# A change to a kernel

A Trainium2 kernel in raw Bass. Each change is traced through the code before it is run; then its result is given, and at the end why.

## The inputs

From the reference program:

~~~python
kernel_name = 'mk_prb_d2_jaxref_r8_587b2d'
~~~

The reference program's inputs, by name, type and shape:

~~~text
L0_attn_query: float32 [4, 1024, 128]
L0_attn_key: float32 [4, 256, 128]
L0_attn_value: float32 [4, 256, 128]
L0_attn_in_proj_weight: float32 [384, 128]
L0_attn_out_proj_weight: float32 [128, 128]
L0_ffn_w_gate: float32 [352, 128]
L0_ffn_w_up: float32 [352, 128]
L0_ffn_w_down: float32 [128, 352]
L1_attn_Wq: float32 [128, 128]
L1_attn_Wk: float32 [128, 128]
L1_attn_Wv: float32 [128, 128]
L1_attn_Wo: float32 [128, 128]
L1_attn_bo: float32 [128]
L1_attn_Wconv: float32 [128, 128, 3]
L1_ffn_gate_w: float32 [128, 8]
L1_ffn_bias: float32 [8]
L1_ffn_up_w: float32 [8, 128, 512]
L1_ffn_up_b: float32 [8, 512]
L1_ffn_down_w: float32 [8, 512, 128]
L1_ffn_down_b: float32 [8, 128]
L1_ffn_sw_up: float32 [128, 512]
L1_ffn_sb_up: float32 [512]
L1_ffn_sw_down: float32 [512, 128]
L1_ffn_sb_down: float32 [128]
~~~

## The kernel

This version passes the check below. Parts that the changes do not touch are left out, as marked.

~~~python
from contextlib import ExitStack
import concourse.bass as bass
from concourse import mybir
ALU = mybir.AluOpType
ACT = mybir.ActivationFunctionType
F32 = mybir.dt.float32
BF16 = mybir.dt.bfloat16
I32 = mybir.dt.int32
U32 = mybir.dt.uint32
AX = mybir.AxisListType
P = 128
B, T, E = 4, 1024, 128
H, D = 16, 8
TILES = B * T // P
CHUNK = 512
CHUNKS = B * T // CHUNK
CT = CHUNK // P
INNER = 352
FPB = 16
STRIDE = 3
KEYS1 = 1 + (T - STRIDE) // STRIDE + 1
EXPERTS, HID = 8, 512
HT = HID // P
GH = 4
GROUPS = H // GH
PARTS = 3
PROWS = 6 * D
KROWS = 2 * PROWS
VW = 32
EPS = 1e-5
LOW0 = -1e30
LOW1 = -1e9
EXPONENT = 0x7F800000
MAGIC = 1.5 * 2.0 ** 22
START = 1
TUNING = [(8, 2800, 600, 1500, 1000), (10, 2800, 600, 2400, 1000)]
FIXED = 48
COUNTS = {
    "project": """
# ... lines 40 to 46 stand in the diff
    "between": """
        o_staged o_turned ot_copied projected x_added stats_done moment_steps root_steps xn_ready
        xn_turned xnt_copied xnt_saved q_projected q_copied split_steps q_stored logits_done conv_done
        conv_copied k_projected k_copied v_projected v_copied k_stored router_steps sigmoid_done
        conv_split""",
    "experts": """
        x_staged o_staged up_done gelu_done down_done expert_done o_turned ot_copied projected
        bias_steps part_added expert_added res_steps res_ready out_stored""",
}
COUNTS["attention0"] = COUNTS["attention1"] = COUNTS.pop("attention")
def prime(sp, semaphores):
    for semaphore in semaphores.values():
# ... lines 59 to 62 left out
def fp4_scales(eng, x, amax, scale, inverse, step, base):
    eng.tensor_reduce(amax, x, AX.X, ALU.max, apply_absolute_value=True).then_inc(step, 1)
    eng.wait_ge(step, base + 1)
    eng.tensor_scalar(scale, amax, 1.0 / 6.0, 1e-12, ALU.mult, ALU.max).then_inc(step, 1)
    eng.wait_ge(step, base + 2)
    eng.reciprocal(amax, scale).then_inc(step, 1)
# ... lines 69 to 71 left out
def fp4_round(eng, x, v, m, scale, inverse, out, step, base, out_free=None):
# ... lines 73 to 82 left out
    eng.tensor_tensor(v, v, m, ALU.subtract).then_inc(step, 1)
# ... lines 84 to 86 left out
    return eng.tensor_tensor(out, v, scale.unsqueeze(2).broadcast_to(wide), ALU.mult)
def prepare_weights(nc, io, sb):
    with ExitStack() as ctx:
        def tmp(name, shape, dt=F32):
            return ctx.enter_context(nc.sbuf_tensor(name, shape, dt))
        def sem(name):
            return ctx.enter_context(nc.semaphore(name))
        NB = (6 * P + INNER) // FPB
        wn = tmp("wn", [P, NB, FPB])
        wv = tmp("wv", [P, NB, FPB])
        wm = tmp("wm", [P, NB, FPB])
        wam = tmp("wam", [P, NB])
        wsc = tmp("wsc", [P, NB])
# ... lines 100 to 106 stand in the diff
        operands_set = sem("operands_set")
        flat = wn[:, :, :].rearrange("p a b -> p (a b)")
        FULL = INNER // P * P
        REST = INNER - FULL
        block = ctx.enter_context(nc.Block())
        @block.sync
        def _(sp):
            for counts in sb["counts"].values():
                prime(sp, counts)
# ... lines 116 to 122 stand in the diff
                    rows = min(P, INNER - t * P)
                    sp.dma_start(flat[0:rows, (3 * n + t) * P:(3 * n + t + 1) * P],
                                 w[t * P:t * P + rows, :]).then_inc(w_in, 16)
            sp.dma_start(flat[:, 6 * P:6 * P + INNER], io["w_down"]).then_inc(w_in, 16)
            sp.dma_start(sb["wqkv"][:, :], io["wqkv"]).then_inc(qkv_in, 16)
            loads = [(sb["wout"][:, :], io["wout"]),
                     (sb["wq1"][:, :], io["wq1"]), (sb["wk1"][:, :], io["wk1"]), (sb["wv1"][:, :], io["wv1"]),
                     (sb["wo1"][:, :], io["wo1"]), (sb["wconv"][:, :, :], io["wconv"]),
                     (sb["gw"][:, :], io["gate_w"]), (sb["gbias"][:, :], io["gate_bias"]),
# ... lines 132 to 141 left out
            sp.wait_ge(qkv_in, 16)
        @block.gpsimd
        def _(pool):
# ... lines 145 to 155 left out
            for name in ("ident", "identb"):
                pool.affine_select(out=sb[name][:, :], in_=sb[name][:, :], compare_op=ALU.not_equal, fill=1.0,
                                   base=0, pattern=[[-1, P]], channel_multiplier=1).then_inc(shaped, 1)
            pool.affine_select(out=sb["mask_s0"][:, :], in_=sb["mask_s0"][:, :], compare_op=ALU.is_ge, fill=LOW0,
                               base=0, pattern=[[-1, P]], channel_multiplier=1).then_inc(shaped, 1)
            pool.affine_select(out=sb["mask_t0"][:, :], in_=sb["mask_t0"][:, :], compare_op=ALU.is_ge, fill=LOW0,
                               base=0, pattern=[[1, P]], channel_multiplier=-1).then_inc(shaped, 1)
            for r in range(STRIDE):
                m = sb["mask_s1"][:, r, :]
                pool.affine_select(out=m, in_=m, compare_op=ALU.is_ge, fill=LOW1, base=r,
                                   pattern=[[-STRIDE, m.shape[1]]], channel_multiplier=1).then_inc(shaped, 1)
            m = sb["mask_t1"][:, :]
            pool.affine_select(out=m, in_=m, compare_op=ALU.is_ge, fill=LOW1, base=0,
                               pattern=[[1, m.shape[1]]], channel_multiplier=-STRIDE).then_inc(shaped, 1)
# ... lines 170 to 188 stand in the diff
            dve.wait_ge(w_in, 16 * 7)
            fp4_scales(dve, wn[:, :, :], wam[:, :], wsc[:, :], winv[:, :], w_step, 0)
            fp4_round(dve, wn[:, :, :], wv[:, :, :], wm[:, :, :], wsc[:, :], winv[:, :], wn[:, :, :],
                      w_step, 4).then_inc(w_step, 1)
        @block.tensor
        def _(pe):
            pe.wait_ge(shaped, 2)
            pe.wait_ge(w_step, 10)
# ... lines 197 to 207 left out
        def _(act):
            act.wait_ge(w_turned, 1)
            act.activation(sb["wg"][:, :], gt[0][:, 0:INNER], ACT.Copy).then_inc(w_copied, 1)
            act.wait_ge(w_turned, 2)
            act.activation(sb["wu"][:, :], gt[1][:, 0:INNER], ACT.Copy).then_inc(w_copied, 1)
            act.wait_ge(w_turned, 3)
            act.activation(sb["wd"][:, 0:2, :], gt[2][:, 0:FULL].rearrange("p (t n) -> p t n", n=P),
                           ACT.Copy).then_inc(w_copied, 1)
            act.activation(sb["wd"][0:REST, 2, :], gt[2][0:REST, FULL:FULL + P], ACT.Copy).then_inc(w_copied, 1)
def moments(dve, stats, mean, var, tmp, step, base):
    n_half = P // 2
    dve.tensor_tensor(mean, stats[:, :, 1], stats[:, :, 4], ALU.add).then_inc(step, 1)
    dve.tensor_tensor(tmp, stats[:, :, 1], stats[:, :, 4], ALU.subtract).then_inc(step, 1)
# ... lines 221 to 226 left out
def split_parts(pool, x, rest, parts, step, base, passed):
    pool.tensor_scalar(parts[:, 0, :], x, 1.0, 0.0, ALU.mult, ALU.add).then_inc(step, 1)
    pool.wait_ge(step, base + 1)
    pool.tensor_tensor(rest, x, parts[:, 0, :], ALU.subtract).then_inc(step, 1)
    wait_apart(pool, step, base + 2, passed)
    pool.tensor_scalar(parts[:, 1, :], rest, 1.0, 0.0, ALU.mult, ALU.add).then_inc(step, 1)
    pool.wait_ge(step, base + 3)
    pool.tensor_tensor(parts[:, 2, :], rest, parts[:, 1, :], ALU.subtract).then_inc(step, 1)
K_ROW_PARTS = (0, 0, 0, 1, 1, 2)
Q_ROW_PARTS = ((0, 3), (3, 2), (5, 1))
LOADS = 2 * (len(Q_ROW_PARTS) + 1)
Q_STORES, K_STORES = 16 * PARTS, 16 * len(K_ROW_PARTS)
def store_parts(sp, where, rows, parts, first, count, stored):
    for row, part in enumerate(rows):
        dst = where[:, row, :, :, bass.ds(first, count)].rearrange("g d a t -> g (d a) t")
        sp.dma_start(dst, parts[:, part, :]).then_inc(stored, 16)
def load_operands(sp, sb, dram, layer, keys, b, g):
    loaded = sb["loaded"][layer][g]
    for odd in range(2):
        r0 = PROWS * odd
        for product, n in Q_ROW_PARTS:
            src = dram[f"q{layer}"][2 * g + odd, 0:n, :, :, bass.ds(b * T, T)].rearrange("n d a t -> (n d) a t")
            sp.dma_start(sb["qp"][g][r0 + product * D:r0 + (product + n) * D, odd:GH:2, 0:T], src).then_inc(loaded, 16)
        src = dram[f"k{layer}"][2 * g + odd, :, :, :, bass.ds(b * keys, keys)].rearrange("n d a t -> (n d) a t")
        sp.dma_start(sb["kp"][g][r0:r0 + PROWS, :, 0:keys], src).then_inc(loaded, 16)
def normalise_project(nc, sb, dram):
    with ExitStack() as ctx:
        def tmp(name, shape, dt=F32):
            return ctx.enter_context(nc.sbuf_tensor(name, shape, dt))
        def bank(name):
            return ctx.enter_context(nc.psum_tensor(name, [P, 512], F32))
        NB = CHUNK // FPB
        xn, xv, xm, xq = (tmp(n, [P, CHUNK]) for n in ("n_xn", "n_v", "n_m", "n_xq"))
        am, sc, inv = (tmp(n, [P, NB]) for n in ("n_am", "n_sc", "n_inv"))
# ... lines 261 to 267 stand in the diff
        blocks = lambda a: a[:, :].rearrange("p (a b) -> p a b", b=FPB)
        X = sb["x"]
        block = ctx.enter_context(nc.Block())
        @block.vector
        def _(dve):
            with dve.Fori(0, CHUNKS) as n:
                dve.wait_ge(s["xn_turned"], START + n)
                for t in range(CT):
                    dve.tensor_scalar(xn[:, t * P:(t + 1) * P], X[:, bass.ds(n * CT + t, 1), :],
                                      sb["mean"][:, bass.ds(n * CT + t, 1)], sb["rstd"][:, bass.ds(n * CT + t, 1)],
                                      ALU.subtract, ALU.mult).then_inc(s["xn_ready"], 1)
                dve.wait_ge(s["xn_ready"], START + (n + 1) * CT)
                fp4_scales(dve, blocks(xn), am[:, :], sc[:, :], inv[:, :], s["xq_steps"], START + n * 10)
                fp4_round(dve, blocks(xn), blocks(xv), blocks(xm), sc[:, :], inv[:, :], blocks(xq),
# ... lines 282 to 306 stand in the diff
        def _(pe):
            def turn_xn(n):
                pe.wait_ge(s["xn_ready"], START + (n + 1) * CT)
                pe.wait_ge(s["xnt_copied"], START + n)
                for t in range(CT):
                    last = pe.transpose(p_xn[:, t * P:(t + 1) * P], xn[:, t * P:(t + 1) * P], sb["ident"][:, :])
                last.then_inc(s["xn_turned"], 1)
            def turn_xq(n):
                pe.wait_ge(s["xq_steps"], START + (n + 1) * 10)
                pe.wait_ge(s["xqt_copied"], START + n)
                for t in range(CT):
                    last = pe.transpose(p_xq[:, t * P:(t + 1) * P], xq[:, t * P:(t + 1) * P], sb["ident"][:, :])
                last.then_inc(s["xq_turned"], 1)
            def project(n):
                pe.wait_ge(s["xnt_copied"], START + n + 1)
                for i, done in enumerate(("q_projected", "k_projected")):
                    pe.wait_ge(s["heads_done"], START + 2 * n)
                    pe.matmul(p_qk[i][:, :], sb["wqkv"][:, i * E:(i + 1) * E], xnt[:, :],
                              start=True, stop=True).then_inc(s[done], 1)
                pe.wait_ge(s["v_copied"], START + n)
                for t in range(CT):
                    last = pe.matmul(p_v[:, t * P:(t + 1) * P], xnt[:, t * P:(t + 1) * P],
                                     sb["wqkv"][:, 2 * E:3 * E], start=True, stop=True)
                last.then_inc(s["v_projected"], 1)
            turn_xn(0)
            project(0)
            with pe.Fori(1, CHUNKS) as n:
                turn_xn(n)
                turn_xq(n - 1)
                project(n)
            turn_xq(CHUNKS - 1)
        @block.scalar
        def _(act):
            def copy_xn(n):
                act.wait_ge(s["xn_turned"], START + n + 1)
                act.wait_ge(s["v_projected"], START + n)
                act.activation(xnt[:, :], p_xn[:, :], ACT.Copy).then_inc(s["xnt_copied"], 1)
            def copy_xq(n):
# ... lines 345 to 371 stand in the diff
        def tmp(name, shape, dt=F32):
            return ctx.enter_context(nc.sbuf_tensor(name, shape, dt))
        def bank(name):
            return ctx.enter_context(nc.psum_tensor(name, [P, 512], F32))
        NB = INNER // FPB
        REST = INNER % P
        PAIRS = TILES // 2
        xs = tmp("f_xs", [P, 2 * P])
        act_gate = tmp("f_silu", [P, 2 * INNER])
# ... lines 381 to 384 left out
        p_up = [bank(f"f_pu{i}") for i in range(2)]
        p_turn = [bank(f"f_pt{i}") for i in range(2)]
        p_down = bank("f_pd")
        s = sb["counts"]["ffn"]
        HS = 2 + 4 + 6
        flat = lambda a: a[:, :, :].rearrange("p a b -> p (a b)")
        block = ctx.enter_context(nc.Block())
        @block.sync
# ... lines 393 to 404 stand in the diff
                pe.wait_ge(s["x_staged"], START + i + 1)
                for u in range(2):
                    if not first:
                        pe.wait_ge(s["silu_done"], START + 2 * (i - 1) + u + 1)
                        pe.wait_ge(s["hidden_steps"], START + HS * (i - 1) + u + 1)
                    pe.matmul(p_gate[u][:, 0:INNER], xs[:, u * P:(u + 1) * P], sb["wg"][:, :], start=True, stop=True)
                    pe.matmul(p_up[u][:, 0:INNER], xs[:, u * P:(u + 1) * P], sb["wu"][:, :], start=True, stop=True)\
                        .then_inc(s["gate_up_done"], 1)
            def turn(i):
                pe.wait_ge(s["hidden_steps"], START + (i + 1) * HS)
                pe.wait_ge(s["hqt_copied"], START + 4 * i)
                for u in range(2):
# ... lines 417 to 420 left out
                    last.then_inc(s["hq_turned"], 1)
            def down(i):
                pe.wait_ge(s["y_added"], START + i)
                for u in range(2):
                    pe.wait_ge(s["hqt_copied"], START + 4 * i + 2 * u + 2)
                    for k in range(3):
                        rows = min(P, INNER - k * P)
                        last = pe.matmul(p_down[:, u * P:(u + 1) * P], hqt[0:rows, u, k, :], sb["wd"][0:rows, k, :],
                                         start=(k == 0), stop=(k == 2))
                last.then_inc(s["down_done"], 1)
            gate_up(0, first=True)
            gate_up(1)
            with pe.Fori(1, PAIRS - 1) as i:
# ... lines 434 to 436 left out
            for i in (PAIRS - 2, PAIRS - 1):
# ... lines 438 to 440 left out
        def _(act):
            def silu(i, first=False):
                for u in range(2):
                    act.wait_ge(s["gate_up_done"], START + 2 * i + u + 1)
                    if not first:
                        act.wait_ge(s["hidden_steps"], START + HS * (i - 1) + u + 1)
                    act.activation(act_gate[:, u * INNER:(u + 1) * INNER], p_gate[u][:, 0:INNER], ACT.Silu)\
                        .then_inc(s["silu_done"], 1)
            def copy(i):
                act.wait_ge(s["down_done"], START + i)
                for u in range(2):
                    act.wait_ge(s["hq_turned"], START + 2 * i + u + 1)
                    act.activation(hqt[:, u, 0:2, :], p_turn[u][:, 0:2 * P].rearrange("p (k n) -> p k n", n=P),
                                   ACT.Copy).then_inc(s["hqt_copied"], 1)
                    act.activation(hqt[0:REST, u, 2, :], p_turn[u][0:REST, 2 * P:3 * P], ACT.Copy)\
                        .then_inc(s["hqt_copied"], 1)
            silu(0, first=True)
            silu(1)
            with act.Fori(1, PAIRS - 1) as i:
                copy(i - 1)
                silu(i + 1)
            copy(PAIRS - 2)
            copy(PAIRS - 1)
        @block.vector
        def _(dve):
            step = s["hidden_steps"]
            def add(i):
                dve.wait_ge(s["down_done"], START + i + 1)
                xt = sb["x"][:, bass.ds(2 * i, 2), :]
                dve.tensor_tensor(xt, xt, p_down[:, 0:2 * P].rearrange("p (a e) -> p a e", e=E), ALU.add)\
                    .then_inc(s["y_added"], 1)
            def hidden(i, with_add=True):
                base = START + HS * i
                for u in range(2):
                    dve.wait_ge(s["silu_done"], START + 2 * i + u + 1)
# ... lines 476 to 481 left out
                fp4_round(dve, h[:, :, :], hv[:, :, :], hm[:, :, :], sc[:, :], inv[:, :], hq[:, :, :],
                          step, base + 6, (s["hq_turned"], START + 2 * i)).then_inc(step, 1)
            hidden(0, with_add=False)
            hidden(1, with_add=False)
            with dve.Fori(2, PAIRS) as i:
                hidden(i)
            add(PAIRS - 2)
            add(PAIRS - 1)
class Geometry:
    def __init__(self, layer):
        self.layer = layer
        self.keys = T if layer == 0 else KEYS1
        self.key_tiles = -(-self.keys // P)
        self.fills, self.steps = [], []
        for qt in range(T // P):
            if layer == 0:
                lead, width = (CHUNK if qt >= CT else 0), P * (qt % CT + 1)
                if lead:
                    for j in range(GH):
                        self.fills.append(dict(heads=[j], qt=qt, k0=0, width=CHUNK, mask=None, partial=True))
                mask_w, mask_r = P, 0
            else:
                lead, width = 0, (P * qt + P - 1) // STRIDE + 1
                mask_w, mask_r = width - P * qt // STRIDE, P * qt % STRIDE
            per = 4 if width <= 128 else 2 if width <= 256 else 1
            for j in range(0, GH, per):
                self.fills.append(dict(heads=list(range(j, j + per)), qt=qt, k0=lead, width=width,
                                       mask=(mask_r, mask_w), partial=False))
        for c in range(T // CHUNK):
            last_key = (c + 1) * CHUNK - 1 if layer == 0 else ((c + 1) * CHUNK - 1) // STRIDE
            reach = P if layer == 0 else P * STRIDE
            for kt in range(last_key // P + 1):
                first_q = kt * reach - c * CHUNK
                off = max(0, first_q)
                end = min(CHUNK, first_q + reach)
                mask = (off - first_q, end - off) if end > off else None
                self.steps.append(dict(c=c, kt=kt, rows=min(P, self.keys - kt * P), off=off, mask=mask,
# ... lines 519 to 522 left out
    def pair_cost(self, st):
        return 2 * (CHUNK - st["off"] + FIXED + (st["mask"][1] + FIXED if st["mask"] else 0))
    def halves(self, st):
        return [(st["off"], CHUNK)] if st["off"] >= CHUNK // 2 else [(st["off"], CHUNK // 2), (CHUNK // 2, CHUNK)]
    def batch_schedule(self, first, last):
# ... lines 528 to 532 left out
        def put(cost, *entry):
            nonlocal now
            out.append((now, entry))
            now += cost
        def weigh(before, half):
# ... lines 538 to 540 left out
            if half < len(halves):
                put(4 * (halves[half][1] - halves[half][0] + FIXED), "weigh", g, n, half)
                if st["last"] and half == len(halves) - 1:
                    put(0, "end", g, st["c"], 0)
                    out.append((now + self.out_time, ("turn_out", g, st["c"], 0)))
                    out.append((now + self.out_time + self.scale_time, ("scale_out", g, st["c"], 0)))
        before = None
        for g in range(GROUPS):
            starts.append(now)
            for n, st in enumerate(self.steps):
                for pair in range(2):
                    put(self.pair_cost(st), "pair", g, n, pair)
                    if before:
                        weigh(before, pair)
                before = (g, n)
            put(0, "next_load", g, 0, 0)
        starts.append(now)
        for half in range(2):
            weigh(before, half)
        length = now / GROUPS
        cost = [len(f["heads"]) * f["width"] + FIXED for f in self.fills]
        for g in range(1, GROUPS if last else GROUPS + 2):
            for k in range(self.F):
                if (g == 1 and k < self.lead) or (g == GROUPS + 1 and k >= self.lead):
                    continue
                at = starts[g - 1] + length * (sum(cost[:k]) - sum(cost[:self.lead])) / sum(cost)
                out.append((at, ("fill", g, k, 0)))
                if k == self.F - 1:
                    out.append((at + 1, ("tail", g, 0, 0)))
                    out.append((at + self.tail_time, ("turn_max", g, 0, 0)))
                    out.append((at + self.tail_time + self.copy_time, ("copy_max", g, 0, 0)))
        return [e for _, e in sorted(out, key=lambda x: x[0])]
def attention(nc, sb, dram, layer):
# ... lines 574 to 576 left out
    mask_s = [sb["mask_s0"][:, :]] if layer == 0 else [sb["mask_s1"][:, r, :] for r in range(STRIDE)]
    mask_t = sb[f"mask_t{layer}"]
    with ExitStack() as ctx:
        def tmp(name, shape, dt=F32):
            return ctx.enter_context(nc.sbuf_tensor(f"a{layer}_{name}", shape, dt))
        def sem(name):
            return ctx.enter_context(nc.semaphore(f"a{layer}_{name}"))
        RING = 3
        probs = [tmp(f"probs{i}", [P, GH, CHUNK]) for i in range(RING)]
        tops = [tmp(f"tops{i}", [P, GH, T // P]) for i in range(2)]
        tops_lead = [tmp(f"tops_lead{i}", [P, GH, T // P - CT]) for i in range(2)]
        top_rest = tmp("top_rest", [P, GH, T // P])
        top_parts = tmp("top_parts", [P, PARTS, GH, T // P], BF16)
        top_rows = tmp("top_rows", [PARTS * GH * (T // P), P], BF16)
        o_raw = tmp("o_raw", [P, CHUNK])
# ... lines 592 to 598 left out
        def batches(eng, body):
            with eng.Fori(0, B - 1) as b:
                body(b, geo.batch_schedule(False, False), False)
            body(B - 1, geo.batch_schedule(False, True), True)
        @block.sync
        def _(sp):
            def run(b, schedule, last):
                for what, g, k, part in schedule:
                    n = b * GROUPS + g
                    if what == "copy_max":
                        sp.wait_ge(s["maxima_copied"], START + n + 1)
                        sp.dma_start(sb["qp"][g % GROUPS][KROWS:KROWS + PARTS, :, :].rearrange("r j t -> r (j t)"),
                                     top_rows[:, :]).then_inc(s["maxima_stored"], 16)
                    if what == "next_load" and not last:
                        sp.wait_ge(s["scores_t_ready"], START + 2 * S * (n + 1))
                        load_operands(sp, sb, dram, layer, geo.keys, b + 1, g)
# ... lines 615 to 617 left out
        def _(pool):
            def stage(b, g):
                n = b * GROUPS + g
                kt, full = geo.key_tiles, geo.keys // P
                f0 = g % GROUPS * GH * D
                v0 = (b if isinstance(g, int) and g < GROUPS else b + 1) * kt
                dst = sb["vh"][g % 2]
                last = pool.tensor_copy(dst[:, 0:full, :, 0:D],
                                        v_all[:, bass.ds(v0, full), f0:f0 + GH * D]
                                        .rearrange("p k (j d) -> p k j d", d=D))
                if full < kt:
                    last.then_inc(s["v_staged"], 1)
                    rows = geo.keys - full * P
                    last = pool.tensor_copy(dst[0:rows, full, :, 0:D],
                                            v_all[0:rows, bass.ds(v0 + full, 1), f0:f0 + GH * D]
                                            .rearrange("p k (j d) -> p (k j) d", d=D))
                last.then_inc(s["v_staged"], 1)
            stage(0, 0)
            stage(0, 1)
            def run(b, schedule, last):
                for g in range(GROUPS):
                    if last and g >= GROUPS - 2:
                        continue
                    pool.wait_ge(s["pv_done"], START + S * (b * GROUPS + g + 1))
                    stage(b, g + 2)
# ... lines 643 to 645 left out
        def _(pe):
            def fill(b, g, k):
                f, slot = geo.fills[k], g % GROUPS
                at = (b * GROUPS + g) * F + k
                if k == 0:
                    pe.wait_ge(sb["loaded"][layer][slot], 16 * LOADS * (b + g // GROUPS + 1))
                if not (isinstance(b, int) and g == 0 and k < 2):
# ... lines 653 to 660 left out
                for i, j in enumerate(f["heads"]):
                    last = pe.matmul(bank[:, i * room:i * room + w],
                                     sb["qp"][slot][0:KROWS, j, f["qt"] * P:(f["qt"] + 1) * P],
                                     sb["kp"][slot][0:KROWS, j // 2, f["k0"]:f["k0"] + w],
                                     start=not f["mask"], stop=True, skip_group_check=True)
                last.then_inc(s["scores_ready"], 1)
            def pair(b, g, k, half, local):
                st, slot = geo.steps[k], g
                n = b * GROUPS + g
                if k == 0 and half == 0:
                    pe.wait_ge(s["maxima_stored"], START + 16 * (n + 1))
                pe.wait_ge(s["exp_done"], START + 2 * (b * GROUPS * S + local) + half - (1 if local or half else 0))
                off = st["off"]
                for i in range(2):
                    out = p_st[half][0:st["rows"], i, :]
                    if st["mask"]:
                        m0, mw = st["mask"]
                        pe.matmul(out[:, off:off + mw], sb["identb"][:, 0:st["rows"]], mask_t[:, m0:m0 + mw],
                                  start=True, stop=False, skip_group_check=True)
                for i in range(2):
                    last = pe.matmul(p_st[half][0:st["rows"], i, off:CHUNK],
                                     sb["kp"][slot][0:KROWS + PARTS, half, st["kt"] * P:st["kt"] * P + st["rows"]],
                                     sb["qp"][slot][0:KROWS + PARTS, 2 * half + i,
                                                    st["c"] * CHUNK + off:(st["c"] + 1) * CHUNK],
                                     start=not st["mask"], stop=True, skip_group_check=True)
                last.then_inc(s["scores_t_ready"], 1)
            def weigh(b, g, k, half, local):
                st = geo.steps[k]
                n = b * GROUPS + g
                if half == 0:
# ... lines 691 to 694 left out
                    pe.wait_ge(s["exp_done"], START + 2 * (b * GROUPS * S + local + 1))
                halves = geo.halves(st)
                c0, c1 = halves[half]
                for j in range(GH):
                    last = pe.matmul(p_o[VW * j:VW * (j + 1), c0:c1], sb["vh"][g % 2][0:st["rows"], st["kt"], j, :],
                                     probs[local % RING][0:st["rows"], j, c0:c1],
# ... lines 701 to 704 left out
            def run(b, schedule, last):
                turned, outs = 1, 0
                for what, g, k, part in schedule:
                    n = b * GROUPS + g
                    if what == "fill":
                        fill(b, g, k)
                    if what == "pair":
                        pair(b, g, k, part, g * S + k)
                    if what == "weigh":
                        weigh(b, g, k, part, g * S + k)
                    if what == "turn_max":
                        pe.wait_ge(s["split_steps"], START + geo.split * (n + 1))
                        pe.wait_ge(s["o_done"], START + b * 2 * GROUPS + outs)
# ... lines 718 to 721 left out
                    if what == "turn_out":
                        pe.wait_ge(s["o_copied"], START + 2 * n + k + 1)
                        pe.wait_ge(s["maxima_copied"], START + b * GROUPS + turned)
# ... lines 725 to 742 left out
        def _(act):
            def run(b, schedule, last):
                for what, g, k, part in schedule:
                    n = b * GROUPS + g
                    if what == "copy_max":
                        act.wait_ge(s["maxima_turned"], START + n + 1)
                        act.wait_ge(s["maxima_stored"], START + 16 * n)
                        act.activation(top_rows[:, :], p_turn[0:top_rows.shape[0], 0:P // 2].bitcast(BF16), ACT.Copy)\
                            .then_inc(s["maxima_copied"], 1)
                    if what == "pair":
                        st, local = geo.steps[k], g * S + k
                        if part == 0:
                            act.wait_ge(s["pv_done"], START + b * GROUPS * S + max(0, local - RING + 1))
                        act.wait_ge(s["scores_t_ready"], START + 2 * (b * GROUPS * S + local) + part + 1)
                        act.activation(probs[local % RING][0:st["rows"], 2 * part:2 * part + 2, st["off"]:CHUNK],
                                       p_st[part][0:st["rows"], :, st["off"]:CHUNK], ACT.Exp)\
                            .then_inc(s["exp_done"], 1)
                    if what == "end":
                        act.wait_ge(s["pv_done"], START + S * n + 1 + max(
                            i for i, st in enumerate(geo.steps) if st["c"] == k))
                        act.wait_ge(s["o_turned"], START + 2 * n + k)
                        act.activation(o_raw[:, :], p_o[:, :], ACT.Copy).then_inc(s["o_copied"], 1)
# ... lines 765 to 767 left out
        def _(dve):
            def fill(b, g, k):
                f = geo.fills[k]
                w, nh, h0 = f["width"], len(f["heads"]), f["heads"][0]
                dve.wait_ge(s["scores_ready"], START + (b * GROUPS + g) * F + k + 1)
# ... lines 773 to 776 left out
            def tail(b, g):
                n = b * GROUPS + g
# ... lines 779 to 781 left out
                if layer == 0:
                    later = top[:, :, CT:T // P]
# ... lines 784 to 790 left out
                dve.scalar_tensor_tensor(top_rest[:, :, :], top[:, :, :], -1.0, top_parts[:, 0, :, :],
                                         ALU.mult, ALU.subtract).then_inc(s["split_steps"], 1)
# ... lines 793 to 795 left out
                dve.tensor_tensor(top_parts[:, 2, :, :], top_rest[:, :, :], top_parts[:, 1, :, :], ALU.subtract)\
                    .then_inc(s["split_steps"], 1)
            def run(b, schedule, last):
                for what, g, k, part in schedule:
                    n = b * GROUPS + g
# ... lines 801 to 804 left out
                    if what == "scale_out":
# ... lines 806 to 809 left out
                        out = sb["o"][:, bass.ds(b * (T // P) + k * CT, CT), g * GH * D:(g + 1) * GH * D]
# ... lines 811 to 815 left out
def between_layers(nc, sb, dram):
    BT = T // P
    KT = -(-KEYS1 // P)
    with ExitStack() as ctx:
        def tmp(name, shape, dt=F32):
            return ctx.enter_context(nc.sbuf_tensor("b_" + name, shape, dt))
        def bank(name):
            return ctx.enter_context(nc.psum_tensor("b_" + name, [P, 512], F32))
        o_st, o_t, xn = tmp("o_st", [P, CHUNK]), tmp("o_t", [P, CHUNK]), tmp("xn", [P, CHUNK])
        xnt = tmp("xnt", [P, T])
        kct, kf, qf, rest = tmp("kct", [P, KEYS1]), tmp("kf", [P, KEYS1]), tmp("qf", [P, CHUNK]), tmp("rest", [P, CHUNK])
        q_parts = [tmp(f"q_parts{i}", [P, PARTS, CHUNK], BF16) for i in range(2)]
        k_parts = tmp("k_parts", [P, PARTS, KEYS1], BF16)
# ... lines 829 to 831 left out
        top, where = tmp("top", [P, BT, 8]), tmp("where", [P, BT, 8], U32)
# ... lines 833 to 840 left out
        def run(eng, chunk, batch=None):
            with eng.Fori(0, B - 1) as b:
# ... lines 843 to 846 left out
            chunk(CHUNKS - 1, CHUNKS - 2, B - 1, 0)
            chunk(None, CHUNKS - 1, B - 1, 1)
            if batch:
                batch(B - 1)
        @block.gpsimd
        def _(pool):
# ... lines 853 to 859 left out
            def chunk(following, n, b, c, more=False):
# ... lines 861 to 863 left out
                wait_apart(pool, s["q_stored"], START + Q_STORES * (2 * b), sb["passed"])
                split_parts(pool, qf[:, :], rest[:, :], q_parts[c][:, :, :], s["split_steps"], START + 4 * n,
                            sb["passed"])
                pool.wait_ge(s["split_steps"], START + 4 * n + 4)
            def batch(b):
                pool.wait_ge(s["k_copied"], START + b + 1)
                wait_apart(pool, s["k_stored"], START + K_STORES * b, sb["passed"])
# ... lines 871 to 876 left out
        def _(sp):
# ... lines 878 to 885 left out
            sp.wait_ge(s["q_stored"], START + Q_STORES * 2)
            sp.wait_ge(s["k_stored"], START + K_STORES)
# ... lines 888 to 891 left out
            sp.wait_ge(s["q_stored"], START + Q_STORES * CHUNKS)
            sp.wait_ge(s["k_stored"], START + K_STORES * B)
        @block.tensor
        def _(pe):
# ... lines 896 to 901 left out
            def project(n):
                pe.wait_ge(s["ot_copied"], START + n + 1)
                pe.wait_ge(s["x_added"], START + n)
                for t in range(CT):
                    last = pe.matmul(p_y[:, t * P:(t + 1) * P], o_t[:, t * P:(t + 1) * P], sb["wout"][:, :],
                                     start=True, stop=True)
                last.then_inc(s["projected"], 1)
# ... lines 909 to 928 left out
            def batch(b):
# ... lines 930 to 938 left out
                pe.wait_ge(s["v_copied"], START + 2 * b)
                for t in range(KT):
                    rows = min(P, KEYS1 - t * P)
# ... lines 942 to 948 left out
        def _(act):
            def copy_o(n):
                act.wait_ge(s["o_turned"], START + n + 1)
                act.wait_ge(s["projected"], START + n)
                act.activation(o_t[:, :], p_t[:, :], ACT.Copy).then_inc(s["ot_copied"], 1)
            def chunk(following, n, b, c, more=False):
# ... lines 955 to 961 left out
                act.activation(xnt[:, c * CHUNK:(c + 1) * CHUNK], p_xn[:, :], ACT.Copy).then_inc(s["xnt_copied"], 1)
                act.wait_ge(s["q_projected"], START + n + 1)
                act.wait_ge(s["split_steps"], START + 4 * n)
                act.activation(qf[:, :], p_q[:, :], ACT.Copy, scale=D ** -0.5).then_inc(s["q_copied"], 1)
            def batch(b):
                act.wait_ge(s["conv_done"], START + b + 1)
                act.activation(kct[:, 1:KEYS1], p_c[:, 0:KEYS1 - 1], ACT.Copy).then_inc(s["conv_copied"], 1)
                act.wait_ge(s["xnt_copied"], START + 2 * b + 2)
                act.activation(kct[:, 0:1], xnt[:, 0:1], ACT.Copy).then_inc(s["conv_copied"], 1)
                act.wait_ge(s["k_projected"], START + b + 1)
                act.wait_ge(s["conv_split"], START + 4 * b)
                act.activation(kf[:, :], p_k[:, 0:KEYS1], ACT.Copy).then_inc(s["k_copied"], 1)
                act.wait_ge(s["v_projected"], START + b + 1)
                full = KEYS1 // P
                act.activation(sb["v1"][:, bass.ds(b * KT, full), :],
                               p_v[:, 0:full * P].rearrange("p (t f) -> p t f", f=P), ACT.Copy)\
                    .then_inc(s["v_copied"], 1)
                rows = KEYS1 - full * P
                act.activation(sb["v1"][0:rows, bass.ds(b * KT + full, 1), :],
                               p_v[0:rows, full * P:(full + 1) * P].rearrange("p (t f) -> p t f", f=P), ACT.Copy)\
                    .then_inc(s["v_copied"], 1)
# ... lines 983 to 987 left out
        def _(dve):
# ... lines 989 to 992 left out
            def save(n, c):
                dve.wait_ge(s["xnt_copied"], START + n + 1)
                dve.tensor_copy(sb["big"][:, bass.ds(n * CHUNK, CHUNK)],
                                xnt[:, c * CHUNK:(c + 1) * CHUNK]).then_inc(s["xnt_saved"], 1)
            def normalise(n, beside):
                tiles = bass.ds(n * CT, CT)
# ... lines 999 to 1025 left out
            def batch(b):
# ... lines 1027 to 1035 left out
                for t in range(BT):
                    dve.max_index(where[:, t, :], top[:, t, :], sig[:, t, :]).then_inc(step, 1)
                at = base + 1 + 2 * BT
                dve.wait_ge(step, START + at)
                dve.tensor_copy(where_f[:, :, :], where[:, :, 0:2]).then_inc(step, 1)
# ... lines 1041 to 1060 left out
def experts(nc, sb, out):
    ALL = EXPERTS + 1
    UPS = ALL * HT
    with ExitStack() as ctx:
        def tmp(name, shape, dt=F32):
            return ctx.enter_context(nc.sbuf_tensor("e_" + name, shape, dt))
        def bank(name):
            return ctx.enter_context(nc.psum_tensor("e_" + name, [P, 512], F32))
# ... lines 1069 to 1083 left out
        def _(pool):
            def stage_x(n, par):
                pool.tensor_copy(xc[par][:, :], sb["big"][:, bass.ds(n * CHUNK, CHUNK)]).then_inc(s["x_staged"], 1)
# ... lines 1087 to 1093 left out
            with pool.Fori(1, CHUNKS // 2) as i:
                for par in range(2):
                    pool.wait_ge(s["up_done"], START + UPS * (2 * i + par - 1))
# ... lines 1097 to 1099 left out
        def _(pe):
            def chunk(n, par):
                for k in range(UPS + BEHIND):
                    if k < UPS:
                        e, h = k // HT, k % HT
                        if k == 0:
                            pe.wait_ge(s["x_staged"], START + n + 1)
# ... lines 1107 to 1109 left out
                    if k >= BEHIND:
# ... lines 1111 to 1118 left out
                        last.then_inc(s["down_done"], 1)
# ... lines 1120 to 1138 left out
        def _(act):
            with act.Fori(0, CHUNKS) as n:
                for k in range(UPS):
                    act.wait_ge(s["up_done"], START + UPS * n + k + 1)
                    act.wait_ge(s["down_done"], START + UPS * n + max(0, k - HR + 1))
                    act.activation(hidden[k % HR][:, :], p_up[k % UR][:, :], ACT.Gelu,
                                   bias=sb["upb"][:, k // HT, k % HT:k % HT + 1]).then_inc(s["gelu_done"], 1)
                    if k == HT + 1:
                        act.wait_ge(s["o_turned"], START + n + 1)
                        act.wait_ge(s["projected"], START + n)
                        act.activation(o_t[:, :], p_t[:, :], ACT.Copy).then_inc(s["ot_copied"], 1)
        @block.vector
        def _(dve):
            with dve.Fori(0, CHUNKS) as n:
# ... lines 1153 to 1163 left out
                for e in range(ALL):
                    dve.wait_ge(s["down_done"], START + UPS * n + HT * (e + 1))
# ... lines 1166 to 1192 left out
        def _(sp):
# ... lines 1194 to 1196 left out
            sp.wait_ge(s["out_stored"], START + 16 * CHUNKS)
def build(nc, io, out):
    with ExitStack() as ctx:
        sb = {}
# ... lines 1201 to 1207 left out
        sb["qp"] = [ctx.enter_context(nc.sbuf_tensor(f"qp{i}", [KROWS + PARTS, GH, T], BF16)) for i in range(GROUPS)]
        sb["kp"] = [ctx.enter_context(nc.sbuf_tensor(f"kp{i}", [KROWS + PARTS, GH // 2, T], BF16)) for i in range(GROUPS)]
# ... lines 1210 to 1229 left out
        sb["counts"] = {stage: {n: ctx.enter_context(nc.semaphore(f"{stage}_{n}")) for n in names.split()}
                        for stage, names in COUNTS.items()}
        sb["loaded"] = [[ctx.enter_context(nc.semaphore(f"loaded{layer}_{g}")) for g in range(GROUPS)]
# ... lines 1233 to 1236 left out
        dram = {f"{name}{layer}": nc.dram_tensor(f"{name}{layer}_parts", [2 * GROUPS, rows, D, 2, B * n], BF16,
# ... lines 1238 to 1247 left out
def kernel(**inputs):
# ... lines 1249 to 1252 left out
    rows = lambda v: np.ascontiguousarray(np.broadcast_to(v, (P,) + v.shape))
# ... lines 1254 to 1277 left out
~~~

## The check

Each version is built for the chip and then run in the instruction-level simulator with its race detector on. The run must end, and the outputs must be finite and agree with the reference within bounds. A version can fail by a data race, a semaphore race, a deadlock, NaN or inf, wrong values, a read of memory that it has not written, or a refusal by the build. The simulator fills memory that was never written with NaN and refuses most reads of bytes that still belong to an earlier tile.

## Change 1, to the kernel above

~~~diff
--- before.py
+++ after.py
@@ -40,7 +40,7 @@
         xn_ready xq_steps xn_turned xnt_copied q_projected k_projected v_projected xq_turned xqt_copied
         qk_copied heads_done rests_done middles_done tails_done v_copied q_stored k_stored""",
     "ffn": """
-        x_staged gate_up_done silu_done hidden_steps hq_turned hqt_copied down_done y_added""",
+        operand_cleared x_staged gate_up_done silu_done hidden_steps hq_turned hqt_copied down_done y_added""",
     "attention": """
         scores_ready maxima_done split_steps maxima_turned maxima_copied maxima_stored scores_t_ready
         exp_done pv_done v_staged o_copied o_turned inverse_done o_done""",
@@ -100,7 +100,7 @@
         winv = tmp("winv", [P, NB])
         gt = [ctx.enter_context(nc.psum_tensor(f"wt_psum{i}", [P, 512], F32)) for i in range(3)]
         stats, var, mtmp = tmp("n_stats", [P, TILES, 6]), tmp("n_var", [P, TILES]), tmp("n_tmp", [P, TILES])
-        w_zero, w_in, x_in, qkv_in = sem("w_zero"), sem("w_in"), sem("x_in"), sem("qkv_in")
+        w_zero, w_in, x_in, qkv_in = sem("w_zero"), sem("w_in"), [sem(f"x_in{b}") for b in range(B)], sem("qkv_in")
         stats_done, moment_steps, root_steps = sem("stats_done"), sem("moment_steps"), sem("root_steps")
         built, shaped, w_step, w_turned, w_copied = (
             sem("built"), sem("shaped"), sem("w_step"), sem("w_turned"), sem("w_copied"))
@@ -116,7 +116,7 @@
             x_view = io["x"].rearrange("b (g p) e -> p (b g) e", p=P)
             for b in range(B):
                 tiles = slice(b * T // P, (b + 1) * T // P)
-                sp.dma_start(sb["x"][:, tiles, :], x_view[:, tiles, :]).then_inc(x_in, 16)
+                sp.dma_start(sb["x"][:, tiles, :], x_view[:, tiles, :]).then_inc(x_in[b], 16)
             sp.wait_ge(w_zero, 1)
             for n, w in enumerate((io["w_gate"], io["w_up"])):
                 for t in range(3):
@@ -170,19 +170,20 @@
             for n in range(2):
                 pool.memset(sb["vh"][n][:, :, :, D:D + 1], 1.0).then_inc(shaped, 1)
             pool.tensor_copy(sb["iota8"][:, :], sb["iota8i"][:, :]).then_inc(shaped, 1)
+            pool.wait_ge(shaped, 4 + STRIDE + 1 + 2 + 1)
+            for s in range(GROUPS):
+                pool.memset(sb["kp"][s][KROWS:KROWS + PARTS, :, :], 1.0).then_inc(operands_set, 1)
+                pool.wait_ge(operands_set, s + 1)
             pool.wait_ge(moment_steps, 6)
             pool.tensor_scalar(var[:, :], var[:, :], 1.0, EPS, ALU.mult, ALU.add).then_inc(root_steps, 1)
             pool.wait_ge(root_steps, 1)
             pool.tensor_tensor(sb["rstd"][:, :], var[:, :], sb["minus_half"][:, 0:TILES], ALU.pow).then_inc(root_steps, 1)
-            for s in range(GROUPS):
-                pool.memset(sb["qp"][s][0:KROWS, :, :], 0.0).then_inc(operands_set, 1)
         @block.vector
         def _(dve):
             dve.memset(flat, 0.0).then_inc(w_zero, 1)
-            for s in range(GROUPS):
-                dve.memset(sb["kp"][s][KROWS:KROWS + PARTS, :, :], 1.0).then_inc(operands_set, 1)
-            dve.wait_ge(x_in, 16 * B)
             for g in range(TILES):
+                if g % (T // P) == 0:
+                    dve.wait_ge(x_in[g // (T // P)], 16)
                 dve.bn_stats(stats[:, g, :], sb["x"][:, g, :]).then_inc(stats_done, 1)
             dve.wait_ge(stats_done, TILES)
             moments(dve, stats, sb["mean"][:, :], var[:, :], mtmp[:, :], moment_steps, 0)
@@ -261,7 +262,10 @@
         xnt = tmp("n_xnt", [P, CHUNK])
         qk = [tmp(f"n_qk{i}", [P, CHUNK]) for i in range(2)]
         rest = [tmp(f"n_rest{i}", [P, CHUNK]) for i in range(2)]
-        parts = [tmp(f"n_parts{i}", [P, PARTS, CHUNK], BF16) for i in range(2)]
+        parts = [[tmp(f"n_parts{i}", [P, PARTS, CHUNK], BF16) for i in range(2)]]
+        spare = sb["o"][:, :, :].rearrange("p a e -> p (a e)").bitcast(BF16)
+        parts.append([spare[:, i * PARTS * CHUNK:(i + 1) * PARTS * CHUNK].rearrange("p (r t) -> p r t", r=PARTS)
+                      for i in range(2)])
         p_xn, p_xq, p_v = bank("n_pxn"), bank("n_pxq"), bank("n_pv")
         p_qk = [bank("n_pq"), bank("n_pk")]
         s = sb["counts"]["project"]
@@ -282,25 +286,30 @@
                           s["xq_steps"], START + n * 10 + 4, (s["xq_turned"], START + n)).then_inc(s["xq_steps"], 1)
         @block.gpsimd
         def _(pool):
-            with pool.Fori(0, CHUNKS) as n:
-                for i in range(2):
-                    pool.wait_ge(s["qk_copied"], START + 2 * n + i + 1)
-                    pool.wait_ge(s["heads_done"], START + 2 * n + i + 1)
-                    pool.tensor_tensor(rest[i][:, :], qk[i][:, :], parts[i][:, 0, :], ALU.subtract)\
-                        .then_inc(s["rests_done"], 1)
-                for i in range(2):
-                    pool.wait_ge(s["rests_done"], START + 2 * n + i + 1)
-                    pool.wait_ge(s["middles_done"], START + 2 * n + i + 1)
-                    pool.tensor_tensor(parts[i][:, 2, :], rest[i][:, :], parts[i][:, 1, :], ALU.subtract)\
-                        .then_inc(s["tails_done"], 1)
+            with pool.Fori(0, CHUNKS // 2) as pair:
+                for par in range(2):
+                    n = 2 * pair + par
+                    for i in range(2):
+                        pool.wait_ge(s["qk_copied"], START + 2 * n + i + 1)
+                        pool.wait_ge(s["heads_done"], START + 2 * n + i + 1)
+                        pool.wait_ge(s["tails_done"], START + 2 * n)
+                        pool.tensor_tensor(rest[i][:, :], qk[i][:, :], parts[par][i][:, 0, :], ALU.subtract)\
+                            .then_inc(s["rests_done"], 1)
+                    for i in range(2):
+                        pool.wait_ge(s["rests_done"], START + 2 * n + i + 1)
+                        pool.wait_ge(s["middles_done"], START + 2 * n + i + 1)
+                        pool.tensor_tensor(parts[par][i][:, 2, :], rest[i][:, :], parts[par][i][:, 1, :], ALU.subtract)\
+                            .then_inc(s["tails_done"], 1)
         @block.sync
         def _(sp):
-            with sp.Fori(0, CHUNKS) as n:
-                for i, (where, rows, stored) in enumerate((("q0", range(PARTS), "q_stored"),
-                                                           ("k0", K_ROW_PARTS, "k_stored"))):
-                    sp.wait_ge(s["middles_done"], START + 2 * n + i + 1)
-                    sp.wait_ge(s["tails_done"], START + 2 * n + i + 1)
-                    store_parts(sp, dram[where], rows, parts[i], n * CHUNK, CHUNK, s[stored])
+            with sp.Fori(0, CHUNKS // 2) as pair:
+                for par in range(2):
+                    n = 2 * pair + par
+                    for i, (where, rows, stored) in enumerate((("q0", range(PARTS), "q_stored"),
+                                                               ("k0", K_ROW_PARTS, "k_stored"))):
+                        sp.wait_ge(s["middles_done"], START + 2 * n + i + 1)
+                        sp.wait_ge(s["tails_done"], START + 2 * n + i + 1)
+                        store_parts(sp, dram[where], rows, parts[par][i], n * CHUNK, CHUNK, s[stored])
             sp.wait_ge(s["q_stored"], START + Q_STORES * CHUNKS)
             sp.wait_ge(s["k_stored"], START + K_STORES * CHUNKS)
         @block.tensor
@@ -345,27 +354,33 @@
                 act.wait_ge(s["xq_turned"], START + n + 1)
                 act.activation(sb["big"][:, bass.ds(n * CHUNK, CHUNK)], p_xq[:, :], ACT.Copy)\
                     .then_inc(s["xqt_copied"], 1)
-            def project(n):
+            def project(n, par):
                 for i, (done, stored, count, scale) in enumerate((("q_projected", "q_stored", Q_STORES, D ** -0.5),
                                                                   ("k_projected", "k_stored", K_STORES, 1.0))):
                     act.wait_ge(s[done], START + n + 1)
                     act.wait_ge(s["rests_done"], START + 2 * n)
                     act.activation(qk[i][:, :], p_qk[i][:, :], ACT.Copy, scale=scale).then_inc(s["qk_copied"], 1)
-                    act.wait_ge(s[stored], START + count * n)
-                    act.activation(parts[i][:, 0, :], p_qk[i][:, :], ACT.Copy, scale=scale)\
+                    if not (isinstance(n, int) and n == 0):
+                        act.wait_ge(s[stored], START + count * (n - 1))
+                    act.activation(parts[par][i][:, 0, :], p_qk[i][:, :], ACT.Copy, scale=scale)\
                         .then_inc(s["heads_done"], 1)
                 act.wait_ge(s["v_projected"], START + n + 1)
                 act.activation(sb["v0"][:, bass.ds(n * CT, CT), :],
                                p_v[:, :].rearrange("p (t f) -> p t f", f=P), ACT.Copy).then_inc(s["v_copied"], 1)
                 for i in range(2):
                     act.wait_ge(s["rests_done"], START + 2 * n + i + 1)
-                    act.activation(parts[i][:, 1, :], rest[i][:, :], ACT.Copy).then_inc(s["middles_done"], 1)
+                    act.activation(parts[par][i][:, 1, :], rest[i][:, :], ACT.Copy).then_inc(s["middles_done"], 1)
             copy_xn(0)
-            project(0)
-            with act.Fori(1, CHUNKS) as n:
-                copy_xn(n)
-                copy_xq(n - 1)
-                project(n)
+            project(0, 0)
+            copy_xn(1)
+            copy_xq(0)
+            project(1, 1)
+            with act.Fori(1, CHUNKS // 2) as pair:
+                for par in range(2):
+                    n = 2 * pair + par
+                    copy_xn(n)
+                    copy_xq(n - 1)
+                    project(n, par)
             copy_xq(CHUNKS - 1)
 def quantised_ffn(nc, sb, dram):
     with ExitStack() as ctx:
@@ -393,12 +408,18 @@
         def _(sp):
             sp.wait_ge(sb["later_in"], 16 * sb["later_loads"])
             for g in range(GROUPS):
+                sp.wait_ge(s["operand_cleared"], START + g + 1)
                 load_operands(sp, sb, dram, 0, T, 0, g)
         @block.gpsimd
         def _(pool):
-            with pool.Fori(0, PAIRS) as i:
+            def stage(i):
                 pool.wait_ge(s["gate_up_done"], START + 2 * i)
                 pool.tensor_copy(xs[:, :], sb["big"][:, bass.ds(i * 2 * P, 2 * P)]).then_inc(s["x_staged"], 1)
+            for g in range(GROUPS):
+                stage(g)
+                pool.memset(sb["qp"][g][0:KROWS, :, :], 0.0).then_inc(s["operand_cleared"], 1)
+            with pool.Fori(GROUPS, PAIRS) as i:
+                stage(i)
         @block.tensor
         def _(pe):
             def gate_up(i, first=False):
~~~

### Trace

1. Hunks in order.
   - COUNTS["ffn"]: new name `operand_cleared`.
   - prepare_weights semaphores: `x_in` becomes a list of B = 4.
   - sync: each x load increments `x_in[b]`.
   - gpsimd/vector of prepare_weights: the memset of `kp[s]` rows 96:99 moves from Vector to Pool, with waits on `shaped` and `operands_set`. The memset of `qp[s]` rows 0:96 leaves this stage. Vector waits per batch before `bn_stats`.
   - normalise_project buffers: `parts` becomes two sets of two, and the second set is a BF16 view of `sb["o"]`.
   - normalise_project gpsimd and sync: loops over pairs, `parts[par][i]`, an added wait on `tails_done`.
   - normalise_project scalar: `project(n, par)`, with the wait on `q_stored`/`k_stored` loosened from `count * n` to `count * (n - 1)`.
   - quantised_ffn sync and gpsimd: the `qp` clearing is placed between the first four stagings, and each load waits on `operand_cleared`.

2. Does `pool.wait_ge(shaped, 4 + STRIDE + 1 + 2 + 1)` have 11 increments? The identities give 2, `mask_s0` and `mask_t0` give 2, `mask_s1` gives 3, `mask_t1` gives 1, `vh` gives 2 and `iota8` gives 1. The sum is 11. `operands_set` is local, goes 1, 2, 3, 4, and each wait follows its own memset. Only Pool increments it in the new text. No cycle is present, since `moment_steps` comes from Vector, which does not wait on these memsets in the printed lines.

3. x loads: batch b fills tiles 8b to 8b+7. Vector waits `x_in[0]` at g = 0, `x_in[1]` at 8, `x_in[2]` at 16 and `x_in[3]` at 24, each for 16. One DMA per semaphore makes 16 mean that this DMA landed, which agrees with the Trainium skill's DMA page. The reads of tile g are covered.

4. Who writes the second set of `parts`? Each view needs 3 x 512 = 1536 BF16 elements, and two need 3072. The allocation of `sb["o"]` is left out; `scale_out` indexes it at `b * (T // P) + k * CT`, up to tile 31, with 128 columns, so it has at least 4096 elements per partition and fits in either dtype. Attention writes `o` later, and sync at the end of the projection waits for all stores: `START + Q_STORES * CHUNKS` and the K equivalent. The rearranged views slice with a contiguous last dimension of 512 elements. Heads are written by Scalar, middles by Scalar and tails by Pool before their reads, so no unwritten byte is read.

5. Is `rest[i]` overwritten early? At n = 0 Pool waits `tails_done` >= 1, the prime. At n = 1 it waits for START + 2, so both tails of chunk 0 have read `rest`. Scalar's middle read of `rest` at n - 1 finished before Pool's tail at n - 1, which waits on `middles_done`. At n = 7 the value is START + 14, which equals the tails of seven chunks. The compute side of the ring is ordered: for chunk n, Scalar waits `rests_done` START + 2n before writing `qk` and the head, and the last reader of the old head is the subtraction two chunks earlier.

6. Do the stores of chunk n - 2 finish before Scalar overwrites their source at chunk n? The lines are `act.wait_ge(s[stored], START + count * (n - 1))` and then the head write to `parts[par][i][:, 0, :]`. For Q, count = 48, three DMAs of 16 each. Values:
   - n = 0: no wait, set 0 is free.
   - n = 1: wait for START + 0, set 1 is free.
   - n = 2: wait for START + 48 = 49. The intent is that the three stores of chunk 0 are done.
   - n = 4: wait for 145, with the stores of chunks 0, 1 and 2 intended.
   - n = 7: wait for 289, chunks 0 to 5.
   The question is whether chunk 1's stores can already be running when Scalar waits for 49 at n = 2.

7. Sync issues chunk 1's Q stores after `middles_done` >= START + 3 and `tails_done` >= START + 3. Both come from Scalar and Pool working on chunk 1. Scalar's chunk 1 waited only for START + 0 on `q_stored`, and sync itself has no wait on `q_stored` inside the loop. Nothing therefore makes chunk 1's stores start after chunk 0's stores have completed. Six DMAs may be in flight on one semaphore, each adding up to 16.

8. Could queue order rescue it? All are issued from sync. The Trainium skill's DMA page says completion is not FIFO per issuing engine, and that two DMAs in flight sharing one semaphore let a wait pass on the later one's engine increments. So the value 49 can be made of, for example, 40 increments of chunk 0 and 8 of chunk 1. Scalar then writes `parts[0][0][:, 0, :]` while a chunk 0 store may still read it. In the old text the wait was for `count * n`, with exactly n chunks issued by then, since chunk n's stores need chunk n's head. That wait demanded every increment; the new one does not.

9. Is the same pattern harmless in between_layers? There the ring of two waits for `START + Q_STORES * (2 * b)`. At its first chunk in a batch this counts all stores issued, and the second chunk repeats a value already reached by the same engine. That differs from the new form. K has the same fault with count 96: at n = 2 the wait is for START + 96, while 192 increments may be pending.

10. The ffn stage: Pool does stage(0), clears qp0, stage(1), clears qp1, and so on to 3, then loops i = 4..15. `gate_up_done` for stage(1) needs START + 2, supplied by PE's first pair after `x_staged`. Sync waits `operand_cleared` START + g + 1 before `load_operands` for g, so the loads land after the zeros. PE does not wait on the loads, hence there is no cycle. The rows of `kp` loaded are 0:96 and the ones rows 96:99 are apart. `operand_cleared` belongs to COUNTS and so is primed through `prime`.

11. Space is unchanged for `parts`, and four semaphores are added. Everything closes except steps 6 to 8. That finding depends on DMA increments from two chunks being able to meet one wait, and no printed line orders them. It is first reachable at chunk 2 in Scalar's `project`, ahead of any later stage. The overwriting of `parts` is a consequence of that wait, so an ambiguous semaphore is the nearer description than a plain unguarded access. The remaining uncertainty is whether the detector orders DMAs of one queue. The forecast is a semaphore race on `q_stored` (and `k_stored`).

Verdict before the run: it fails with a semaphore race (chance of passing: 22 in 100).

### Result

The version failed with a semaphore race.

~~~text
SemaphoreRace: Activation (I-759) waits for semaphore $115 project_q_stored >= 49, which can be met by SP (I-532) (incremented it to 17), SP (I-537) (incremented it to 33), SP (I-542) (incremented it to 49) and also by SP (I-577) (incremented it to 65), SP (I-582) (incremented it to 81), SP (I-587) (incremented it to 97): on hardware the wait may pass after either.
~~~

## Trying a fix

Steps 7 and 8 found it: Scalar's wait for 49 on `project_q_stored` wants chunk 0's stores (17, 33, 49), while chunk 1's (65, 81, 97) may contribute. `k_stored` has the same slip, per step 9. Each buffer set needs its own store semaphores.

~~~diff
--- before.py
+++ after.py
@@ -39,5 +39,6 @@
     "project": """
         xn_ready xq_steps xn_turned xnt_copied q_projected k_projected v_projected xq_turned xqt_copied
-        qk_copied heads_done rests_done middles_done tails_done v_copied q_stored k_stored""",
+        qk_copied heads_done rests_done middles_done tails_done v_copied
+        q_stored0 q_stored1 k_stored0 k_stored1""",
     "ffn": """
         operand_cleared x_staged gate_up_done silu_done hidden_steps hq_turned hqt_copied down_done y_added""",
@@ -310,7 +311,8 @@
                         sp.wait_ge(s["middles_done"], START + 2 * n + i + 1)
                         sp.wait_ge(s["tails_done"], START + 2 * n + i + 1)
-                        store_parts(sp, dram[where], rows, parts[par][i], n * CHUNK, CHUNK, s[stored])
-            sp.wait_ge(s["q_stored"], START + Q_STORES * CHUNKS)
-            sp.wait_ge(s["k_stored"], START + K_STORES * CHUNKS)
+                        store_parts(sp, dram[where], rows, parts[par][i], n * CHUNK, CHUNK, s[f"{stored}{par}"])
+            for par in range(2):
+                sp.wait_ge(s[f"q_stored{par}"], START + Q_STORES * (CHUNKS // 2))
+                sp.wait_ge(s[f"k_stored{par}"], START + K_STORES * (CHUNKS // 2))
         @block.tensor
         def _(pe):
@@ -361,6 +363,5 @@
                     act.wait_ge(s["rests_done"], START + 2 * n)
                     act.activation(qk[i][:, :], p_qk[i][:, :], ACT.Copy, scale=scale).then_inc(s["qk_copied"], 1)
-                    if not (isinstance(n, int) and n == 0):
-                        act.wait_ge(s[stored], START + count * (n - 1))
+                    act.wait_ge(s[f"{stored}{par}"], START + count // 2 * (n - par))
                     act.activation(parts[par][i][:, 0, :], p_qk[i][:, :], ACT.Copy, scale=scale)\
                         .then_inc(s["heads_done"], 1)
~~~

At chunk `n`, `n - par` is twice the number of earlier chunks in that set, so the wait counts every increment then issued on its semaphore; this chunk's stores follow its head. The other set may still be storing. Final waits are START + 192 for Q and START + 384 for K per set. Two semaphores are added and primed. The risks are a left-out use of an old name and a hidden later fault, both thought small. Chance of passing: 84 in 100.

The patched version passed the check.

The pass confirms that no race is left on the stores of either set. The K half had no message or run of its own, and the patched version was not run on a chip. The patch cures the fault: each wait counts every store increment its semaphore can then hold. It gives up neither the doubled buffers nor the overlap of two chunks' stores, and costs a net two semaphores. No other printed place needs mending.

## Why change 1 failed

The rule comes from the Trainium skill's DMA page: completion is not FIFO per issuing engine, and a later DMA's early increments can fill the count of a wait on a shared semaphore. Before the change the wait for `count * n` demanded every increment issued by then. A chip could be harmed: Scalar would overwrite `parts[0][0][:, 0, :]` while a store still reads it.

The trace in hindsight. The forecast of a semaphore race was right, and steps 6 to 8 decided it. The message settles the doubt of step 11: the detector does not take the increments of two stores as ordered merely because SP issued both. Step 4 leaned on the left-out allocation of `sb["o"]`; step 9 leaned on left-out lines around the `between_layers` stores and on the unprinted body of `wait_apart`. The K fault of step 9 is not in the message, but its arithmetic (96 wanted, 192 possible) is of the same kind, and the patched version removes it too. Its pass, with the Pool memsets, the `sb["o"]` view and the ffn clearing unchanged, clears those in the simulator only.

To carry over. When a buffer fed to DMA stores is doubled and the reuse wait is loosened by one round, check whether the newer round's increments on the same semaphore can meet that wait. Every increment that the wait does not count must be ordered after the wait or after the increments that it counts. A semaphore for each buffer set gives that when each wait counts every increment that can have been issued on it by then.
